# Rescheduling the convolution-weight preparation in phase A and the Winograd input transforms in phase B across the Pool, Scalar and Vector engines

A Trainium2 kernel in raw Bass, reviewed for correctness before it was run.

## The reference

~~~python
import numpy as np
import jax
import jax.numpy as jnp
def _softmax(x, axis=-1):
    return jax.nn.softmax(x, axis=axis)
def _gelu(x):
    return jax.nn.gelu(x, approximate=True)
def _silu(x):
    return jax.nn.silu(x)
def _sigmoid(x):
    return jax.nn.sigmoid(x)
def _layernorm(x, axis=-1, eps=1e-05):
    m = jnp.mean(x, axis=axis, keepdims=True)
    v = jnp.var(x, axis=axis, keepdims=True)
    return (x - m) / jnp.sqrt(v + eps)
def _scatter_add(tgt, idx, src, axis=0):
    return tgt.at[idx].add(src)
def _segment_sum(src, seg, n):
    return jax.ops.segment_sum(src, seg, n)
kernel_name = 'mk_decoder_preln_d1_seqx_r2_706232'
def setup_inputs(seed: int=0):
    np.random.seed(seed)
    _w = jnp.asarray
    def _rec_inputs():
        import jax
        import jax.numpy as jnp
        _rk = jax.random.key(seed)
        x = 0.0002417 + 0.9998 * jax.random.normal(jax.random.fold_in(_rk, 1), (1, 4096, 512), jnp.float32)
        _lenS = 4096 - jax.random.randint(jax.random.fold_in(_rk, 7), (1,), 0, max(1, 4096 // 4) + 1, jnp.int32)
        _lenS2 = 3202 - jax.random.randint(jax.random.fold_in(_rk, 8), (1,), 0, max(1, 3202 // 4) + 1, jnp.int32)
        _ctx_1024P = jax.random.normal(jax.random.fold_in(_rk, 11), (1, 16, 512), jnp.float32)
        _ctx_1024c = jax.random.dirichlet(jax.random.fold_in(_rk, 511), 0.3 * jnp.ones((16,), jnp.float32), (1, 3202))
        _ctx_1024t = jnp.einsum('bsk,bkd->bsd', _ctx_1024c, _ctx_1024P)
        _ctx_1024t = _ctx_1024t * jax.lax.rsqrt(jnp.mean(jnp.square(_ctx_1024t)) + 1e-12) * 0.953939
        ctx_1024 = 7.22013e-05 + 1.00017 * (_ctx_1024t + 0.3 * jax.random.normal(jax.random.fold_in(_rk, 611), (1, 3202, 512), jnp.float32))
        return (x, ctx_1024)
    x, ctx_1024 = _rec_inputs()
    def _L0_attn_setup():
        import jax, jax.numpy as jnp
        import numpy as np
        NUM_HEADS = 8
        ROPE_BASE = 10000.0
        def _rope(x):
            b, n, c = x.shape
            k_max = c // 2
            theta = 1.0 / ROPE_BASE ** (jnp.arange(k_max, dtype=jnp.float32) / k_max)
            angles = jnp.arange(n, dtype=jnp.float32)[:, None] * theta
            cos = jnp.cos(angles)
            sin = jnp.sin(angles)
            xr = x[..., 0::2]
            xi = x[..., 1::2]
            pr = cos * xr - sin * xi
            pi = cos * xi + sin * xr
            return jnp.concatenate([pr, pi], axis=-1)
        key = jax.random.key(seed)
        ks = jax.random.split(key, 5)
        b, n, c = (4, 2048, 512)
        x = jax.random.normal(ks[0], (b, n, c), dtype=jnp.float32)
        qk_w = jax.random.normal(ks[1], (c, 2 * c), dtype=jnp.float32) * (1.0 / np.sqrt(c))
        qk_b = jnp.zeros((2 * c,), dtype=jnp.float32)
        lepe_w = jax.random.normal(ks[2], (3, c, c), dtype=jnp.float32) * (1.0 / np.sqrt(3 * c))
        lepe_b = jnp.zeros((c,), dtype=jnp.float32)
        return {'x': x, 'qk_w': qk_w, 'qk_b': qk_b, 'lepe_w': lepe_w, 'lepe_b': lepe_b}
    _L0_attn_all = _L0_attn_setup()
    _L0_attn_in = {k: v for k, v in _L0_attn_all.items() if k in ('qk_w', 'qk_b', 'lepe_w', 'lepe_b')}
    del _L0_attn_all
    def _L0_xattn_setup():
        import jax, jax.numpy as jnp
        import numpy as np
        D_MODEL = 512
        B, S = (4, 1024)
        key = jax.random.key(seed)
        ks = jax.random.split(key, 10)
        s = 1.0 / np.sqrt(D_MODEL)
        return {'k': jax.random.normal(ks[0], (B, S, D_MODEL), jnp.float32), 'v': jax.random.normal(ks[1], (B, S, D_MODEL), jnp.float32), 'q': jax.random.normal(ks[2], (B, S, D_MODEL), jnp.float32), 'Wk': jax.random.normal(ks[3], (D_MODEL, D_MODEL), jnp.float32) * s, 'Wv': jax.random.normal(ks[4], (D_MODEL, D_MODEL), jnp.float32) * s, 'bv': jnp.zeros((D_MODEL,), jnp.float32), 'Wq': jax.random.normal(ks[5], (D_MODEL, D_MODEL), jnp.float32) * s, 'bq': jnp.zeros((D_MODEL,), jnp.float32), 'Wo': jax.random.normal(ks[6], (D_MODEL, D_MODEL), jnp.float32) * s, 'bo': jnp.zeros((D_MODEL,), jnp.float32)}
    _L0_xattn_all = _L0_xattn_setup()
    _L0_xattn_in = {k: v for k, v in _L0_xattn_all.items() if k in ('Wk', 'Wv', 'bv', 'Wq', 'bq', 'Wo', 'bo')}
    del _L0_xattn_all
    def _L0_ffn_setup():
        import jax, jax.numpy as jnp
        import numpy as np
        def _binarize(w):
            alpha = jax.lax.stop_gradient(jnp.mean(jnp.abs(w), axis=1, keepdims=True))
            bw = alpha * jnp.sign(w)
            return w + jax.lax.stop_gradient(bw - w)
        key = jax.random.key(seed)
        k1, k2, k3, k4, k5 = jax.random.split(key, 5)
        D, H = (512, 2048)
        x = jax.random.normal(k1, (64, 196, D), dtype=jnp.float32)
        w1 = jax.random.normal(k2, (H, D), dtype=jnp.float32) * 0.02
        b1 = jax.random.normal(k3, (H,), dtype=jnp.float32) * 0.02
        w2 = jax.random.normal(k4, (D, H), dtype=jnp.float32) * 0.02
        b2 = jax.random.normal(k5, (D,), dtype=jnp.float32) * 0.02
        return {'x': x, 'w1': w1, 'b1': b1, 'w2': w2, 'b2': b2}
    _L0_ffn_all = _L0_ffn_setup()
    _L0_ffn_in = {k: v for k, v in _L0_ffn_all.items() if k in ('w1', 'b1', 'w2', 'b2')}
    del _L0_ffn_all
    return {'x': x, 'ctx_1024': ctx_1024, 'L0_attn_qk_w': _L0_attn_in['qk_w'], 'L0_attn_qk_b': _L0_attn_in['qk_b'], 'L0_attn_lepe_w': _L0_attn_in['lepe_w'], 'L0_attn_lepe_b': _L0_attn_in['lepe_b'], 'L0_xattn_Wk': _L0_xattn_in['Wk'], 'L0_xattn_Wv': _L0_xattn_in['Wv'], 'L0_xattn_bv': _L0_xattn_in['bv'], 'L0_xattn_Wq': _L0_xattn_in['Wq'], 'L0_xattn_bq': _L0_xattn_in['bq'], 'L0_xattn_Wo': _L0_xattn_in['Wo'], 'L0_xattn_bo': _L0_xattn_in['bo'], 'L0_ffn_w1': _L0_ffn_in['w1'], 'L0_ffn_b1': _L0_ffn_in['b1'], 'L0_ffn_w2': _L0_ffn_in['w2'], 'L0_ffn_b2': _L0_ffn_in['b2']}
def reference(x, ctx_1024, L0_attn_qk_w, L0_attn_qk_b, L0_attn_lepe_w, L0_attn_lepe_b, L0_xattn_Wk, L0_xattn_Wv, L0_xattn_bv, L0_xattn_Wq, L0_xattn_bq, L0_xattn_Wo, L0_xattn_bo, L0_ffn_w1, L0_ffn_b1, L0_ffn_w2, L0_ffn_b2):
    import jax
    import jax.numpy as jnp
    def _L0_attn_ref(x, qk_w, qk_b, lepe_w, lepe_b):
        import jax, jax.numpy as jnp
        import numpy as np
        NUM_HEADS = 8
        ROPE_BASE = 10000.0
        def _rope(x):
            b, n, c = x.shape
            k_max = c // 2
            theta = 1.0 / ROPE_BASE ** (jnp.arange(k_max, dtype=jnp.float32) / k_max)
            angles = jnp.arange(n, dtype=jnp.float32)[:, None] * theta
            cos = jnp.cos(angles)
            sin = jnp.sin(angles)
            xr = x[..., 0::2]
            xi = x[..., 1::2]
            pr = cos * xr - sin * xi
            pi = cos * xi + sin * xr
            return jnp.concatenate([pr, pi], axis=-1)
        b, n, c = x.shape
        h = NUM_HEADS
        d = c // h
        qk = x @ qk_w + qk_b
        q, k = jnp.split(qk, 2, axis=-1)
        q = jax.nn.elu(q) + 1.0
        k = jax.nn.elu(k) + 1.0
        q_rope = _rope(q)
        k_rope = _rope(k)
        def to_heads(t):
            return t.reshape(b, n, h, d).transpose(0, 2, 1, 3)
        qh = to_heads(q)
        kh = to_heads(k)
        qr = to_heads(q_rope)
        kr = to_heads(k_rope)
        vh = to_heads(x)
        k_mean = jnp.mean(kh, axis=2, keepdims=True)
        z = 1.0 / (jnp.einsum('bhnd,bhmd->bhnm', qh, k_mean) + 1e-06)
        kv = jnp.einsum('bhnd,bhne->bhde', kr, vh) * (1.0 / jnp.sqrt(jnp.float32(n)))
        out = jnp.einsum('bhnd,bhde->bhne', qr, kv) * z
        out = out.transpose(0, 2, 1, 3).reshape(b, n, c)
        lepe = jax.lax.conv_general_dilated(x, lepe_w, window_strides=(1,), padding='SAME', dimension_numbers=('NWC', 'WIO', 'NWC')) + lepe_b
        return out + lepe
    def _L0_xattn_ref(k, v, q, Wk, Wv, bv, Wq, bq, Wo, bo):
        import jax, jax.numpy as jnp
        import numpy as np
        D_MODEL = 512
        B, S = (4, 1024)
        kp = jnp.einsum('bsd,ed->bse', k, Wk)
        vp = jnp.einsum('bsd,ed->bse', v, Wv) + bv
        qp = jnp.einsum('bsd,ed->bse', q, Wq) + bq
        scale = 1.0 / jnp.sqrt(jnp.float32(kp.shape[-1]))
        scores = jnp.einsum('bqd,bkd->bqk', qp, kp) * scale
        probs = jax.nn.softmax(scores, axis=-1)
        ctx = jnp.einsum('bqk,bkd->bqd', probs, vp)
        return jnp.einsum('bqd,ed->bqe', ctx, Wo) + bo
    def _L0_ffn_ref(x, w1, b1, w2, b2):
        import jax, jax.numpy as jnp
        import numpy as np
        def _binarize(w):
            alpha = jax.lax.stop_gradient(jnp.mean(jnp.abs(w), axis=1, keepdims=True))
            bw = alpha * jnp.sign(w)
            return w + jax.lax.stop_gradient(bw - w)
        bw1 = _binarize(w1)
        h = jnp.einsum('bsd,hd->bsh', x, bw1) + b1
        h = jax.nn.gelu(h, approximate=False)
        bw2 = _binarize(w2)
        out = jnp.einsum('bsh,dh->bsd', h, bw2) + b2
        return out
    x = x + _L0_attn_ref(_layernorm(x, axis=-1), L0_attn_qk_w, L0_attn_qk_b, L0_attn_lepe_w, L0_attn_lepe_b)
    x = x + _L0_xattn_ref(ctx_1024, ctx_1024, _layernorm(x, axis=-1), L0_xattn_Wk, L0_xattn_Wv, L0_xattn_bv, L0_xattn_Wq, L0_xattn_bq, L0_xattn_Wo, L0_xattn_bo)
    x = x + _L0_ffn_ref(_layernorm(x, axis=-1), L0_ffn_w1, L0_ffn_b1, L0_ffn_w2, L0_ffn_b2)
    return x
_drawn_inputs = setup_inputs
def setup_inputs(seed=0):
    import zlib
    import numpy as np
    out = dict(_drawn_inputs(seed))
    spreads = {'L0_attn_qk_b': (0.0, 0.763),
     'L0_attn_lepe_b': (0.0, 0.1),
     'L0_xattn_bv': (0.0, 0.1),
     'L0_xattn_bq': (0.0, 0.522),
     'L0_xattn_bo': (0.0, 0.1)}
    factors = {'L0_ffn_b1': 8.0, 'L0_ffn_b2': 4.657}
    for name, (base, spread) in spreads.items():
        noise = np.random.default_rng([zlib.crc32(name.encode()), seed]).standard_normal(out[name].shape)
        drawn = base * np.exp(spread * noise) if base else spread * noise
        out[name] = jnp.asarray(drawn.astype(out[name].dtype))
    for name, factor in factors.items():
        out[name] = (out[name] * factor).astype(out[name].dtype)
    return out
~~~

## The kernel before

This version passed the check below.

Parts that the change does not touch are left out, as marked.

~~~python
from contextlib import ExitStack
import concourse.bass as bass
from concourse import mybir
F32 = mybir.dt.float32
F16 = mybir.dt.float16
ALU = mybir.AluOpType
ACT = mybir.ActivationFunctionType
AX_X = mybir.AxisListType.X
P = 128
N, C, M, H = 4096, 512, 3202, 2048
T = 512
NB = N // T
SUB = T // P
CT = C // P
HT = H // P
KT = M // P
KX = M - KT * P
NH = 8
DH = C // NH
HALF = C // 2
PAIRS = T // 2
HALO = T + 2
EDGE = 16
EPS = 1e-5
WS = 32.0
SCALE = float(C) ** -0.5
HEAD = 32
RING = 5
HELD = 4
LAG = 3
def build(nc, d):
    with ExitStack() as ctx:
        def sb(name, cols, dt=F32):
            return ctx.enter_context(nc.sbuf_tensor(name, [P, cols], dt))
        heads = []
        def sem(name, owner):
            s = ctx.enter_context(nc.semaphore(name))
# ... lines 38 to 43 left out
        bank = [ctx.enter_context(nc.psum_tensor(f"bank{i}", [P, 512], F32)) for i in range(8)]
# ... lines 45 to 65 left out
        ARENA = 51240
# ... lines 67 to 112 left out
        class Norm:
# ... lines 114 to 124 left out
            def vector_moments(self, dve, n, par, i):
                s0 = n * 8
                dve.wait_ge(self.loaded[par], 16 * i + 16)
                for s in range(SUB):
                    last = nc.vector.bn_stats(stats_v[:, s, :], self.x[par][:, s, :])
                last.then_inc(self.step, 1)
                dve.wait_ge(self.step, HEAD + s0 + 1)
                nc.vector.memset(ve[:, :], EPS)
                for s in range(SUB):
                    last = nc.vector.bn_aggr(mv_v[:, s, :], stats_v[:, s, :])
                last.then_inc(self.step, 1)
                dve.wait_ge(self.step, HEAD + s0 + 2)
                nc.vector.tensor_tensor(ve[:, :], mv_v[:, :, 1], ve[:, :], ALU.add).then_inc(self.step, 1)
            def vector_rstd(self, dve, n):
                s0 = n * 8
                dve.wait_ge(self.sd, HEAD + n + 1)
                nc.vector.reciprocal(r0[:, :], sd[:, :]).then_inc(self.step, 1)
                dve.wait_ge(self.step, HEAD + s0 + 4)
                nc.vector.tensor_tensor(r1[:, :], r0[:, :], r0[:, :], ALU.mult).then_inc(self.step, 1)
                dve.wait_ge(self.step, HEAD + s0 + 5)
                nc.vector.tensor_tensor(r1[:, :], r1[:, :], ve[:, :], ALU.mult).then_inc(self.step, 1)
                dve.wait_ge(self.step, HEAD + s0 + 6)
                nc.vector.tensor_scalar(r1[:, :], r1[:, :], -0.5, 1.5, ALU.mult, ALU.add).then_inc(self.step, 1)
                dve.wait_ge(self.step, HEAD + s0 + 7)
                nc.vector.tensor_tensor(rstd[:, :], r0[:, :], r1[:, :], ALU.mult).then_inc(self.step, 1)
                dve.wait_ge(self.step, HEAD + s0 + 8)
            def vector_xn(self, par):
                for s in range(SUB):
                    nc.vector.tensor_scalar(self.xn[par][:, s, :], self.x[par][:, s, :], mv_v[:, s, 0:1],
                                            rstd[:, s:s + 1], ALU.subtract, ALU.mult).then_inc(self.xn_ready, 1)
            def scalar_sd(self, act, n):
                act.wait_ge(self.step, HEAD + n * 8 + 3)
                nc.scalar.activation(sd[:, :], ve[:, :], ACT.Sqrt).then_inc(self.sd, 1)
            def tensor_turn(self, pe, n, par):
# ... lines 159 to 168 left out
            def vector_lo(self, dve, n, par):
                for j in range(CT):
                    dve.wait_ge(self.hi, HEAD + n * 4 + j + 1)
                    nc.vector.tensor_tensor(self.xT[par][1][:, j, :], bank[4 + j][:, :],
                                            self.xT[par][0][:, j, :], ALU.subtract).then_inc(self.lo, 1)
        a = Carve()
        a_wraw = a.f32(CT, C)
# ... lines 176 to 190 left out
        A_END = 30720
# ... lines 192 to 208 left out
        A = Norm("a", a_x, a_xn, a_xT, a_xload)
# ... lines 210 to 223 left out
        CONV_BANKS = (4, 5, 7, 4, 5, 7, 4, 5)
# ... lines 225 to 418 left out
        CH = M // T
# ... lines 420 to 431 left out
        def _(sp):
# ... lines 433 to 445 left out
            sp.dma_start(a_x[1], one(x_v, 1)).then_inc(a_xload[1], 16)
            sp.dma_start(b_lraw, d["lepe_w"].rearrange("(j p) n -> p j n", p=P)).then_inc(b_wload, 16)
            sp.wait_ge(a_consts, HEAD + 1)
            for v in xT_v:
# ... lines 450 to 487 left out
            def body_b(i, last):
                for u in range(2):
                    n = 2 * i + u
                    if last and u == 0:
                        sp.wait_ge(b_wlo, HEAD + 4 * CT)
                        for k, name in enumerate(("xk", "xq")):
                            sp.dma_start(s_raw[k], rows(name)).then_inc(s_wload, 16)
# ... lines 495 to 530 left out
            def body_c(i, last):
                for u in range(2):
                    n = 2 * i + u
                    if not (last and u):
                        sp.wait_ge(c_store[1 - u], HEAD + 16 * (i + u))
                        load_c(n + 1, 1 - u)
                    if last and u:
                        sp.wait_ge(c_qk, HEAD + KT * NB)
                        sp.dma_start(d_x[0], one(x2_v, 0)).then_inc(d_load[0], 16)
# ... lines 540 to 549 left out
            def body_d(i, last):
                for u in range(2):
                    n = 2 * i + u
                    if not (last and u):
                        sp.wait_ge(d_store[1 - u], HEAD + 16 * (i + u))
                        load_d(n + 1, 1 - u)
# ... lines 556 to 560 left out
            for u in range(2):
                sp.wait_ge(d_store[u], HEAD + 16 * NB // 2)
        @block.gpsimd
        def _(pool):
            nc.gpsimd.memset(zeros16, 0.0).then_inc(a_consts, 1)
            start("pool", pool)
            nc.gpsimd.memset(ident[:, :], 0.0).then_inc(a_eye, 1)
            nc.gpsimd.memset(ones[:, :], 1.0).then_inc(a_eye, 1)
            pool.wait_ge(a_eye, HEAD + 2)
            nc.gpsimd.affine_select(out=ident[:, :], in_=ident[:, :], compare_op=ALU.not_equal, fill=1.0,
                                    base=0, pattern=[[-1, P]], channel_multiplier=1).then_inc(a_eye, 1)
            def pair_loop(body):
                with pool.Fori(0, NB // 2 - 1) as i:
                    body(i, False)
                body(NB // 2 - 1, True)
            pool.wait_ge(b_wload, 16)
            def mix_taps(j):
                g = [tile_of(b_lraw, tap * CT + j) for tap in range(3)]
                pool.wait_ge(b_wlo, HEAD + 4 * j)
                nc.gpsimd.tensor_tensor(b_mix[:, 0, :], g[0], g[2], ALU.add).then_inc(b_mixed, 1)
                pool.wait_ge(b_mixed, HEAD + 2 * j + 1)
                nc.gpsimd.tensor_tensor(b_mix[:, 1, :], b_mix[:, 0, :], g[1], ALU.subtract)
                nc.gpsimd.tensor_tensor(g[1], b_mix[:, 0, :], g[1], ALU.add).then_inc(b_mixed, 1)
            def body_a(i, last):
                for u in range(2):
                    n = 2 * i + u
                    if u == 0:
                        mix_taps(i)
                    pool.wait_ge(a_tabs[u], 32 * i + 32)
                    for t in range(SUB):
                        pool.wait_ge(a_kdone, HEAD + 4 * n + t + 1)
                        pool.wait_ge(a_krdone, HEAD + 4 * n + t - 1)
                        k2 = a_k[t].rearrange("p (h c) -> p h c", h=2)
                        tab = a_cos[u][:, t, :].rearrange("p (o c) -> p o c", o=1).to_broadcast([P, 2, HALF])
                        nc.gpsimd.tensor_tensor(a_rc[t % 2].rearrange("p (h c) -> p h c", h=2), k2, tab, ALU.mult)
                        nc.gpsimd.tensor_tensor(a_rs[t % 2][:, 0:HALF], a_k[t][:, HALF:C], a_sin[u][:, t, :], ALU.mult)
                        nc.gpsimd.tensor_tensor(a_rs[t % 2][:, HALF:C], a_k[t][:, 0:HALF], a_sin[u][:, t, :],
                                                ALU.mult).then_inc(a_rot, 1)
            pair_loop(body_a)
            after_a(pool)
            def add_xT(n):
                pool.wait_ge(b_xT_load, 32 * n + 32)
                pool.wait_ge(b_vd, HEAD + 2 * n)
                nc.gpsimd.tensor_tensor(b_x32, b_xT[0], b_xT[1], ALU.add).then_inc(b_sum, 4)
            def transform(n, k):
                pool.wait_ge(b_sum, HEAD + 4 * n + 4)
                pool.wait_ge(b_vlo, HEAD + 4 * n + k - 1)
                left, right = ((d0, d2), (d3, d1))[k - 2]
                nc.gpsimd.tensor_tensor(b_v32[k % 2], left, right, ALU.subtract).then_inc(b_vp, 1)
            add_xT(0)
            transform(0, 2)
            pool.wait_ge(b_lowload, 32)
            def body_b(i, last):
                for u in range(2):
                    n = 2 * i + u
                    transform(n, 3)
                    pool.wait_ge(f_add, HEAD + n)
                    pool.dma_start(f_raw, d["ffn_w"][bass.ds(n, 1)].rearrange("g p n -> (g p) n")).then_inc(f_load, 16)
                    pool.wait_ge(b_load[u], 48 * i + 48)
                    for t in range(SUB):
                        nc.gpsimd.tensor_tensor(b_x[u][:, t, :], b_x[u][:, t, :], b_lrow, ALU.add).then_inc(b_xb, 1)
                    pool.wait_ge(b_qdone, HEAD + 4 * n + 4)
                    pool.wait_ge(b_rope, HEAD + 2 * n)
                    pool.wait_ge(b_aps, HEAD + 4 * n)
                    nc.gpsimd.tensor_tensor(b_oc, b_q[:, 2:4, :], b_cos[u], ALU.mult)
                    nc.gpsimd.tensor_tensor(b_es, b_q[:, 0:2, :], b_sin[u], ALU.mult).then_inc(b_mpool, 1)
                    if not (last and u):
                        add_xT(n + 1)
                        transform(n + 1, 2)
            pair_loop(body_b)
            after_s(pool)
            def body_c(i, last):
                for u in range(2):
                    n = 2 * i + u
                    pool.wait_ge(Cn.xn_ready, HEAD + 4 * n + 4)
                    for t in range(SUB):
                        nc.gpsimd.tensor_tensor(c_x[u][:, t, :], c_x[u][:, t, :], attn_row[:, :], ALU.add).then_inc(c_xb, 1)
                    pool.wait_ge(c_rs, HEAD + n)
                    for t in range(1, KT):
                        pool.wait_ge(c_exp, HEAD + KT * n + t + 1)
                        if t == 1:
                            nc.gpsimd.tensor_tensor(c_sum, c_S[:, 0, :], c_S[:, 1, :], ALU.add).then_inc(c_add, 1)
                        else:
                            pool.wait_ge(c_add, HEAD + (KT - 1) * n + t - 1)
                            nc.gpsimd.tensor_tensor(c_sum, c_sum, c_S[:, t, :], ALU.add).then_inc(c_add, 1)
            pair_loop(body_c)
            pool.wait_ge(d_bload, 16)
            def body_d(i, last):
                for u in range(2):
                    n = 2 * i + u
                    pool.wait_ge(Dn.xn_ready, HEAD + 4 * n + 4)
                    for t in range(SUB):
                        nc.gpsimd.tensor_tensor(d_x[u][:, t, :], d_x[u][:, t, :], d_b2, ALU.add).then_inc(d_xb, 1)
            pair_loop(body_d)
        @block.scalar
        def _(act):
# ... lines 657 to 662 left out
            A.scalar_sd(act, 0)
            act.wait_ge(a_wload, 48)
            for j in range(CT):
                nc.scalar.activation(a_w[0][:, j, :], a_wraw[:, j, :], ACT.Copy, scale=WS).then_inc(a_whi, 1)
            A.scalar_hi(act, 0, 0)
            A.scalar_sd(act, 1)
            def hi_of(out, src, scale, signal):
                nc.scalar.activation(out, src, ACT.Copy, scale=scale).then_inc(signal, 1)
            def taps_hi(j, k):
                act.wait_ge(b_mixed, HEAD + 2 * j + 2)
                src = (tile_of(b_lraw, CT + j), b_mix[:, 1, :], tile_of(b_lraw, j), tile_of(b_lraw, 2 * CT + j))[k]
                hi_of(tile_of(b_lw[0], k * CT + j), src, WS / 2 if k < 2 else WS, b_whi)
            def act_a(n, t):
                act.wait_ge(a_predone, HEAD + 4 * n + t + 1)
                act.wait_ge(a_kdone, HEAD + 4 * n + t - 1)
                nc.scalar.activation(a_exp[t % 2], a_pre[t % 2], ACT.Exp)
                nc.scalar.activation(a_relu[t % 2], a_pre[t % 2], ACT.Relu).then_inc(a_acts, 1)
            act_a(0, 0)
            act_a(0, 1)
            def body_a(i, last):
                for u in range(2):
                    n = 2 * i + u
                    more = not (last and u)
                    act_a(n, 2)
                    if more:
                        act.wait_ge(a_kps, HEAD + 4 * n)
                        act.wait_ge(a_store[1 - u], HEAD + 32 * (i + u))
                        A.scalar_hi(act, n + 1, 1 - u)
                    if not last:
                        taps_hi(i, 2 * u)
                        taps_hi(i, 2 * u + 1)
                    elif u == 0:
                        for k in range(4):
                            taps_hi(i, k)
                    else:
                        act.wait_ge(b_qload, 16)
                        for j in range(CT):
                            hi_of(b_w[0][:, j, :], b_wraw[:, j, :], WS, b_qwhi)
                    act_a(n, 3)
                    if not last:
                        A.scalar_sd(act, n + 2)
                    if more:
                        act_a(n + 1, 0)
                        act_a(n + 1, 1)
            pair_loop(body_a)
            after_a(act)
            act.wait_ge(b_lowload, 32)
            def v_hi(n, k):
                if k < 2:
                    act.wait_ge(b_vd, HEAD + 2 * n + k + 1)
                else:
                    act.wait_ge(b_vp, HEAD + 2 * n + k - 1)
                act.wait_ge(b_mps, HEAD + 8 * n + 2 * k - 6)
                nc.scalar.activation(b_V[k][0], b_v32[k % 2], ACT.Copy).then_inc(b_vhi, 1)
            for k in range(3):
                v_hi(0, k)
            def body_b(i, last):
                for u in range(2):
                    n = 2 * i + u
                    v_hi(n, 3)
                    for t in range(4):
                        act.wait_ge(b_qps, HEAD + 4 * n + t + 1)
                        act.wait_ge(b_qdone, HEAD + 4 * n + t - 1)
                        nc.scalar.activation(b_exp[t % 2], bank[t % 2][:, :], ACT.Exp, bias=b_bq[:, t:t + 1], scale=1 / WS)
                        nc.scalar.activation(b_relu[t % 2], bank[t % 2][:, :], ACT.Relu, bias=b_bq[:, t:t + 1],
                                             scale=1 / WS).then_inc(b_acts, 1)
                    act.wait_ge(f_store, HEAD + 16 * n)
                    act.wait_ge(f_load, 16 * n + 16)
                    nc.scalar.activation(f_signs, f_raw, ACT.Sign).then_inc(f_sign, 1)
                    nc.scalar.activation(f_raw, f_raw, ACT.Abs).then_inc(f_abs, 1)
                    act.wait_ge(f_sign, HEAD + n + 1)
                    act.dma_start(d["signs"][bass.ds(n, 1)].rearrange("g p n -> (g p) n"), f_signs).then_inc(f_store, 16)
                    if not (last and u):
                        for k in range(3):
                            v_hi(n + 1, k)
            pair_loop(body_b)
            after_b(act)
            for m in range(8):
                act.wait_ge(s_prod, HEAD + m + 1 + (m > 3))
                dst = s_A if m < 4 else s_B
                nc.scalar.activation(dst[0][:, m % 4, :], bank[m % 4][:, :], ACT.Copy, scale=WS).then_inc(s_hi, 1)
                if m == 3:
                    act.wait_ge(s_prod, HEAD + 5)
                    nc.scalar.activation(s_u[:, :, 0], bank[6][:, 0:4], ACT.Copy, scale=WS).then_inc(s_hi, 1)
# ... lines 747 to 763 left out
            def body_s(i, last):
                for u in range(2):
                    n = 2 * i + u
                    kprime_hi(n, T)
                    ctx_hi(n + 1, 1 - u, i + u, M - CH * T if last and u else T)
                    vprime_hi(n, 4)
            with act.Fori(0, CH // 2 - 1) as i:
# ... lines 771 to 779 left out
            def evac_scores(n):
                for t in range(KT):
                    act.wait_ge(c_qk, HEAD + KT * n + t + 1)
                    act.wait_ge(c_lo, HEAD + KT * n + t + 1 - KT)
                    act.wait_ge(c_add, HEAD + (KT - 1) * n + t + 1 - KT + (1 if t == 0 else 0))
                    nc.scalar.activation(c_S[:, t, :], bank[4 + t % 3][:, :], ACT.Identity,
                                         bias=key_bias[:, t:t + 1]).then_inc(c_s, 1)
# ... lines 787 to 818 left out
            def body_d(i, last):
                for u in range(2):
                    n = 2 * i + u
                    more = not (last and u)
                    for t in range(HT):
                        if more and t == 8:
                            Dn.scalar_sd(act, n + 1)
                        act.wait_ge(d_hps, HEAD + HT * n + t + 1)
# ... lines 827 to 833 left out
        def _(dve):
# ... lines 835 to 839 left out
            def lo_part(out, src, hi, scale):
                return nc.vector.scalar_tensor_tensor(out=out, in0=src, scalar=scale, in1=hi,
                                                      op0=ALU.mult, op1=ALU.subtract)
            A.vector_stats(dve, 0, 0, 0)
            A.vector_xn(0)
# ... lines 845 to 849 left out
            def pre_a(n, t):
                dve.wait_ge(a_kps, HEAD + 4 * n + t + 1)
                dve.wait_ge(a_acts, HEAD + 4 * n + t - 1)
                nc.vector.scalar_tensor_tensor(out=a_pre[t % 2], in0=bank[t % 2][:, :], scalar=1 / WS,
                                               in1=a_bias, op0=ALU.mult, op1=ALU.add).then_inc(a_predone, 1)
            def elu_a(n, t):
                dve.wait_ge(a_acts, HEAD + 4 * n + t + 1)
                dve.wait_ge(a_kvdone, HEAD + 4 * n + t - 3)
                nc.vector.scalar_tensor_tensor(out=a_k[t], in0=a_exp[t % 2], scalar=1.0, in1=a_relu[t % 2],
                                               op0=ALU.min, op1=ALU.add).then_inc(a_kdone, 1)
            def rope_a(n, t):
                dve.wait_ge(a_rot, HEAD + 4 * n + t + 1)
                nc.vector.tensor_tensor(a_kr[t][:, 0:HALF], a_rc[t % 2][:, 0:HALF], a_rs[t % 2][:, 0:HALF], ALU.subtract)
                nc.vector.tensor_tensor(a_kr[t][:, HALF:C], a_rc[t % 2][:, HALF:C], a_rs[t % 2][:, HALF:C],
                                        ALU.add).then_inc(a_krdone, 1)
            def taps_lo(j, k):
                dve.wait_ge(b_whi, HEAD + 4 * j + k + 1)
                src = (tile_of(b_lraw, CT + j), b_mix[:, 1, :], tile_of(b_lraw, j), tile_of(b_lraw, 2 * CT + j))[k]
                lo_part(tile_of(b_lw[1], k * CT + j), src, tile_of(b_lw[0], k * CT + j),
                        WS / 2 if k < 2 else WS).then_inc(b_wlo, 1)
            A.vector_moments(dve, 1, 1, 0)
            pre_a(0, 0)
            A.vector_rstd(dve, 1)
            elu_a(0, 0)
            pre_a(0, 1)
            def body_a(i, last):
                for u in range(2):
                    n = 2 * i + u
                    more = not (last and u)
                    if more:
                        dve.wait_ge(a_kvdone, HEAD + 4 * n)
# ... lines 881 to 890 left out
                    elu_a(n, 3)
                    if not last:
                        A.vector_moments(dve, n + 2, u, i + 1)
                    if more:
                        pre_a(n + 1, 0)
                    rope_a(n, 3)
                    if not last:
                        A.vector_rstd(dve, n + 2)
                    if more:
                        elu_a(n + 1, 0)
                        pre_a(n + 1, 1)
                    if not last:
                        taps_lo(i, 2 * u)
                        taps_lo(i, 2 * u + 1)
                    elif u == 0:
                        for k in range(4):
                            taps_lo(i, k)
                    else:
                        dve.wait_ge(b_qload, 16)
                        for j in range(CT):
                            dve.wait_ge(b_qwhi, HEAD + j + 1)
                            lo_part(b_w[1][:, j, :], b_wraw[:, j, :], b_w[0][:, j, :], WS).then_inc(b_qwlo, 1)
            pair_loop(body_a)
            after_a(dve)
            kv_ps = bank[2][:, :].rearrange("p (t c) -> p t c", t=4)
            nc.vector.memset(b_kv, 0.0).then_inc(b_kvset, 1)
            nc.vector.memset(b_km, 0.0).then_inc(b_kvset, 1)
            dve.wait_ge(b_kvset, HEAD + 2)
            for h in range(2):
                o = h * DH
                nc.vector.tensor_scalar(b_kv[o:o + DH, :, o:o + DH], kv_ps[o:o + DH, :, o:o + DH],
                                        float(N) ** -0.5, None, ALU.mult)
            for g in range(4):
                for t in range(4):
                    last = nc.vector.tensor_scalar(b_km[32 * g:32 * g + 32, t, 4 * (t % 2) + g:4 * (t % 2) + g + 1],
                                                   bank[3][32 * g:32 * g + 32, t:t + 1], 1.0 / N, None, ALU.mult)
            last.then_inc(b_kvset, 1)
            for u in range(2):
                nc.vector.memset(f_sum[u], 0.0).then_inc(b_kvset, 1)
            dve.wait_ge(b_kvset, HEAD + 5)
            def transform(n, k):
                dve.wait_ge(b_sum, HEAD + 4 * n + 4)
                nc.vector.tensor_tensor(b_v32[k], d2, d1, (ALU.add, ALU.subtract)[k]).then_inc(b_vd, 1)
            def v_lo(n, k):
                dve.wait_ge(b_vhi, HEAD + 4 * n + k + 1)
                nc.vector.tensor_tensor(b_V[k][1], b_v32[k % 2], b_V[k][0], ALU.subtract).then_inc(b_vlo, 1)
            def transforms(n):
                transform(n, 0)
                transform(n, 1)
                v_lo(n, 0)
                v_lo(n, 1)
            def gather(n, u, k):
                dve.wait_ge(b_mps, HEAD + 8 * n + k + 1)
                if k < 2:
                    dve.wait_ge(b_xb, HEAD + 4 * n + 4)
                else:
                    dve.wait_ge(b_mev, HEAD + 8 * n + k - 1)
                if k == 4:
                    dve.wait_ge(b_aadd, HEAD + 4 * n + 4)
                signs = ((1, 1), (1, -1), (1, 0), (0, 1))[k // 2]
                for e in range(2):
                    if signs[e]:
                        tile = b_x[u][:, 2 * (k % 2) + e, :]
                        last_op = nc.vector.scalar_tensor_tensor(out=tile, in0=bank[CONV_BANKS[k]][:, :],
                                                                 scalar=signs[e] / WS, in1=tile, op0=ALU.mult,
                                                                 op1=ALU.add)
                last_op.then_inc(b_mev, 1)
            transforms(0)
            v_lo(0, 2)
            def body_b(i, last):
                for u in range(2):
                    n = 2 * i + u
                    v_lo(n, 3)
                    dve.wait_ge(b_load[u], 48 * i + 48)
                    dve.wait_ge(b_zps, HEAD + n)
                    dve.wait_ge(b_mpool, HEAD + n)
                    for t in range(4):
                        dve.wait_ge(b_acts, HEAD + 4 * n + t + 1)
                        nc.vector.scalar_tensor_tensor(out=b_q[:, t, :], in0=b_exp[t % 2], scalar=1.0, in1=b_relu[t % 2],
                                                       op0=ALU.min, op1=ALU.add).then_inc(b_qdone, 1)
                    dve.wait_ge(b_qdone, HEAD + 4 * n + 4)
                    dve.wait_ge(b_aps, HEAD + 4 * n)
                    nc.vector.tensor_tensor(b_ec, b_q[:, 0:2, :], b_cos[u], ALU.mult)
                    nc.vector.tensor_tensor(b_os, b_q[:, 2:4, :], b_sin[u], ALU.mult).then_inc(b_mdve, 1)
                    dve.wait_ge(b_mdve, HEAD + n + 1)
                    nc.vector.tensor_tensor(b_qr[:, 0:2, :], b_ec, b_os, ALU.subtract).then_inc(b_rope, 1)
                    gather(n, u, 0)
                    dve.wait_ge(b_mpool, HEAD + n + 1)
                    nc.vector.tensor_tensor(b_qr[:, 2:4, :], b_oc, b_es, ALU.add).then_inc(b_rope, 1)
                    gather(n, u, 1)
                    dve.wait_ge(b_zps, HEAD + n + 1)
                    nc.vector.tensor_scalar(b_den, bank[6][:, 0:SUB * NH].rearrange("p (s h) -> p s h", s=SUB), 1e-6,
                                            None, ALU.add).then_inc(b_zstep, 1)
                    dve.wait_ge(b_zstep, HEAD + 2 * n + 1)
                    nc.vector.reciprocal(b_z, b_den).then_inc(b_zstep, 1)
                    gather(n, u, 2)
                    gather(n, u, 3)
                    dve.wait_ge(b_zstep, HEAD + 2 * n + 2)
                    dve.wait_ge(b_mev, HEAD + 8 * n + 4)
                    for t in range(SUB):
# ... lines 991 to 995 left out
                        if t == 1:
                            dve.wait_ge(f_abs, HEAD + n + 1)
                            dve.wait_ge(f_add, HEAD + n - 1)
                            nc.vector.tensor_tensor(f_sum[u], f_sum[u], f_raw, ALU.add).then_inc(f_add, 1)
                        dve.wait_ge(b_tstep, HEAD + 4 * n + t + 1)
                        nc.vector.tensor_tensor(b_x[u][:, t, :], b_x[u][:, t, :], b_t[t % 2], ALU.add).then_inc(b_aadd, 1)
                    gather(n, u, 4)
                    gather(n, u, 5)
                    if not (last and u):
                        transforms(n + 1)
                    gather(n, u, 6)
                    if not (last and u):
                        v_lo(n + 1, 2)
                    gather(n, u, 7)
            pair_loop(body_b)
            dve.wait_ge(s_wload, 5 * 16)
            after_b(dve)
            for j in range(4):
                last = nc.vector.tensor_scalar(s_bvw[:, j, :], ones[:, :], s_bv[:, j:j + 1], None, ALU.mult)
            last.then_inc(s_bvw_ok, 1)
            for m in range(8):
                dve.wait_ge(s_hi, HEAD + m + 1 + (m > 3))
                dst = s_A if m < 4 else s_B
                lo_part(dst[1][:, m % 4, :], bank[m % 4][:, :], dst[0][:, m % 4, :], WS).then_inc(s_lo, 1)
                if m == 3:
# ... lines 1021 to 1029 left out
            dve.wait_ge(s_prod, HEAD + 10)
            nc.vector.tensor_tensor(attn_row[:, :], bank[7][:, :], attn_row[:, :], ALU.add).then_inc(f_alpha, 1)
            def ctx_lo(n, u, w):
                for j in range(CT):
                    dve.wait_ge(s_chi, HEAD + 4 * n + j + 1)
                    nc.vector.tensor_tensor(s_ctxp[u][1][:, j, 0:w], s_ctx[u][:, j, 0:w], s_ctxp[u][0][:, j, 0:w],
                                            ALU.subtract).then_inc(s_clo, 1)
            def kprime_lo(n, w):
                for j in range(CT):
# ... lines 1039 to 1049 left out
            def bias(n, nt):
                dve.wait_ge(s_bps, HEAD + n + 1)
                for q in range(nt):
                    last = nc.vector.tensor_reduce(s_kb[:, q:q + 1], bank[6][:, 2 * q:2 * q + 2], AX_X, ALU.add)
                last.then_inc(s_kbs, 1)
                dve.wait_ge(s_kbs, HEAD + 2 * n + 1)
# ... lines 1056 to 1082 left out
            def maximum(n):
# ... lines 1084 to 1091 left out
                nc.vector.tensor_reduce(c_ts, bank[5][:, 0:SUB * 2 * KX].rearrange("p (s h k) -> p s k h", s=SUB, h=2),
                                        AX_X, ALU.add).then_inc(c_tstep, 1)
                dve.wait_ge(c_tstep, HEAD + 7 * n + 1)
                nc.vector.tensor_tensor(c_ts, c_ts,
                                        tail_bias[:, :].rearrange("p (o k) -> p o k", o=1).to_broadcast([P, SUB, KX]),
                                        ALU.add).then_inc(c_tstep, 1)
                dve.wait_ge(c_tstep, HEAD + 7 * n + 2)
                nc.vector.tensor_reduce(c_tmax, c_ts, AX_X, ALU.max).then_inc(c_tstep, 1)
# ... lines 1100 to 1109 left out
                nc.vector.tensor_tensor(c_td, c_ts,
                                        c_mcol.rearrange("p (s o) -> p s o", o=1).to_broadcast([P, SUB, KX]),
                                        ALU.subtract).then_inc(c_tstep, 1)
                dve.wait_ge(c_mps, HEAD + n + 1)
                nc.vector.tensor_copy(c_mb, bank[7][:, :]).then_inc(c_mbd, 1)
                dve.wait_ge(c_mbd, HEAD + n + 1)
            def sub(t):
                nc.vector.tensor_tensor(c_S[:, t, :], c_S[:, t, :], c_mb, ALU.subtract).then_inc(c_sub, 1)
            def split(n, t):
                dve.wait_ge(c_exp, HEAD + KT * n + t + 1)
                dve.wait_ge(c_pv, HEAD + KT * n + t - RING + 1)
                nc.vector.tensor_copy(c_ph[t % RING], c_S[:, t, :]).then_inc(c_hi, 1)
                dve.wait_ge(c_hi, HEAD + KT * n + t + 1)
                nc.vector.tensor_tensor(c_pl[t % RING], c_S[:, t, :], c_ph[t % RING], ALU.subtract).then_inc(c_lo, 1)
            def first(n):
                sub(0)
                sub(1)
                split(n, 0)
            def tail(n):
# ... lines 1129 to 1132 left out
                nc.vector.tensor_copy(c_t3[:, :, KX:2 * KX], c_th)
                nc.vector.tensor_tensor(c_t3[:, :, 2 * KX:3 * KX], c_tp, c_th, ALU.subtract).then_inc(c_tstep, 1)
                nc.vector.tensor_reduce(c_tsum, c_tp, AX_X, ALU.add).then_inc(c_tstep, 1)
            def finish(n, u):
                dve.wait_ge(c_rs, HEAD + n + 1)
                dve.wait_ge(c_tstep, HEAD + 7 * n + 7)
                nc.vector.tensor_tensor(c_den, bank[6][:, 0:SUB], c_tsum, ALU.add).then_inc(c_ri, 1)
                dve.wait_ge(c_ri, HEAD + 2 * n + 1)
                nc.vector.reciprocal(c_rinv, c_den).then_inc(c_ri, 1)
                dve.wait_ge(c_ri, HEAD + 2 * n + 2)
                dve.wait_ge(c_xb, HEAD + 4 * n + 4)
                for q in range(SUB):
                    nc.vector.scalar_tensor_tensor(out=c_x[u][:, q, :], in0=bank[q][:, :], scalar=c_rinv[:, q:q + 1],
                                                   in1=c_x[u][:, q, :], op0=ALU.mult, op1=ALU.add).then_inc(c_x2, 1)
            maximum(0)
            first(0)
# ... lines 1149 to 1170 left out
            def body_d(i, last):
                for u in range(2):
                    n = 2 * i + u
                    more = not (last and u)
                    for t in range(HT):
# ... lines 1176 to 1181 left out
                        dve.wait_ge(d_ghi, HEAD + HT * n + t + 1)
                        nc.vector.tensor_tensor(d_gl[:, t, :], d_g[t % 2], d_gh[:, t, :], ALU.subtract).then_inc(d_glo, 1)
                        if more and t == 7:
                            Dn.vector_stats(dve, n + 1, 1 - u, i + u)
# ... lines 1186 to 1189 left out
                    for q in range(SUB):
                        dve.wait_ge(d_ops, HEAD + 4 * n + q + 1)
                        nc.vector.tensor_tensor(d_t[q % 2], bank[q][:, :], alpha2_row[:, :], ALU.mult).then_inc(d_ts, 1)
                        dve.wait_ge(d_ts, HEAD + 4 * n + q + 1)
                        nc.vector.tensor_tensor(d_x[u][:, q, :], d_t[q % 2], d_x[u][:, q, :], ALU.add).then_inc(d_out, 1)
            pair_loop(body_d)
        @block.tensor
        def _(pe_block):
# ... lines 1198 to 1246 left out
            def conv(n, k):
                if k == 0:
                    pe_block.wait_ge(b_mev, HEAD + 8 * n - 1)
                elif k != 2:
                    pe_block.wait_ge(b_mev, HEAD + 8 * n + (0 if k == 1 else k - 2))
                if k % 2 == 0:
                    pe_block.wait_ge(b_vlo, HEAD + 4 * n + k // 2 + 1)
# ... lines 1254 to 1269 left out
            def body_b(i, last):
                for u in range(2):
                    n = 2 * i + u
                    pe_block.wait_ge(b_xT_load, 32 * n + 32)
                    for t in range(4):
# ... lines 1275 to 1278 left out
                        mm.then_inc(b_qps, 1)
                    pe_block.wait_ge(b_wlo, HEAD + 4 * CT)
                    conv(n, 0)
                    conv(n, 1)
                    pe_block.wait_ge(b_kvset, HEAD + 3)
                    pe_block.wait_ge(b_qdone, HEAD + 4 * n + 4)
                    for t in range(SUB):
# ... lines 1286 to 1421 left out
            def body_c(i, last):
                for u in range(2):
# ... lines 1424 to 1451 left out
                    pv(n, KT - 1)
                    pe_block.wait_ge(c_s, HEAD + KT * n + KT + (KT if more else 0))
                    if not more:
                        pe_block.wait_ge(Dn.lo, HEAD + 4)
# ... lines 1456 to 1492 left out
def kernel(x, ctx_1024, L0_attn_qk_w, L0_attn_qk_b, L0_attn_lepe_w, L0_attn_lepe_b, L0_xattn_Wk, L0_xattn_Wv,
# ... lines 1494 to 1525 left out
    d = {k: nc.dram_tensor(k, v.shape, mybir.dt.from_np(v.dtype), kind="ExternalInput").ap() for k, v in arrays.items()}
    for name, shape, dt in (("x1", (N, C), F32), ("x2", (N, C), F32), ("xT_hi", (C, N + 2 * EDGE), F16), ("xT_lo", (C, N + 2 * EDGE), F16),
                            ("signs", (8, P, 4 * C), F16)):
        d[name] = nc.dram_tensor(name, shape, dt, kind="Internal").ap()
    d["out"] = nc.dram_tensor("out", (N, C), F32, kind="ExternalOutput").ap()
# ... lines 1531 to 1534 left out
~~~

## The change

The change spreads the tap mixing over the first three sub-tiles of each even block, so that Pool serves the key rotation first. The two raw taps are split before the two mixed ones, which lets Scalar start without waiting for Pool and gives every trip the same two taps per half. In phase B, transforms 2 and 3 and their hi/lo splits move from the block boundary into the block, transform 3 and its splits behind the query work that is on the critical path. The `f_raw` load is issued earlier, and the `f_sum` memsets move behind the first transforms.

~~~diff
--- before.py
+++ after.py
@@ -572,21 +572,22 @@
             def pair_loop(body):
                 with pool.Fori(0, NB // 2 - 1) as i:
                     body(i, False)
                 body(NB // 2 - 1, True)
-            pool.wait_ge(b_wload, 16)
-            def mix_taps(j):
+            def mix_taps(j, step):
                 g = [tile_of(b_lraw, tap * CT + j) for tap in range(3)]
-                pool.wait_ge(b_wlo, HEAD + 4 * j)
-                nc.gpsimd.tensor_tensor(b_mix[:, 0, :], g[0], g[2], ALU.add).then_inc(b_mixed, 1)
-                pool.wait_ge(b_mixed, HEAD + 2 * j + 1)
-                nc.gpsimd.tensor_tensor(b_mix[:, 1, :], b_mix[:, 0, :], g[1], ALU.subtract)
-                nc.gpsimd.tensor_tensor(g[1], b_mix[:, 0, :], g[1], ALU.add).then_inc(b_mixed, 1)
+                if step == 0:
+                    pool.wait_ge(b_wload, 16)
+                    nc.gpsimd.tensor_tensor(b_mix[:, 0, :], g[0], g[2], ALU.add).then_inc(b_mixed, 1)
+                if step == 1:
+                    pool.wait_ge(b_wlo, HEAD + 4 * j)
+                    pool.wait_ge(b_mixed, HEAD + 2 * j + 1)
+                    nc.gpsimd.tensor_tensor(b_mix[:, 1, :], b_mix[:, 0, :], g[1], ALU.subtract)
+                if step == 2:
+                    nc.gpsimd.tensor_tensor(g[1], b_mix[:, 0, :], g[1], ALU.add).then_inc(b_mixed, 1)
             def body_a(i, last):
                 for u in range(2):
                     n = 2 * i + u
-                    if u == 0:
-                        mix_taps(i)
                     pool.wait_ge(a_tabs[u], 32 * i + 32)
                     for t in range(SUB):
                         pool.wait_ge(a_kdone, HEAD + 4 * n + t + 1)
                         pool.wait_ge(a_krdone, HEAD + 4 * n + t - 1)
@@ -595,8 +596,10 @@
                         nc.gpsimd.tensor_tensor(a_rc[t % 2].rearrange("p (h c) -> p h c", h=2), k2, tab, ALU.mult)
                         nc.gpsimd.tensor_tensor(a_rs[t % 2][:, 0:HALF], a_k[t][:, HALF:C], a_sin[u][:, t, :], ALU.mult)
                         nc.gpsimd.tensor_tensor(a_rs[t % 2][:, HALF:C], a_k[t][:, 0:HALF], a_sin[u][:, t, :],
                                                 ALU.mult).then_inc(a_rot, 1)
+                        if u == 0:
+                            mix_taps(i, t)
             pair_loop(body_a)
             after_a(pool)
             def add_xT(n):
                 pool.wait_ge(b_xT_load, 32 * n + 32)
@@ -607,27 +610,26 @@
                 pool.wait_ge(b_vlo, HEAD + 4 * n + k - 1)
                 left, right = ((d0, d2), (d3, d1))[k - 2]
                 nc.gpsimd.tensor_tensor(b_v32[k % 2], left, right, ALU.subtract).then_inc(b_vp, 1)
             add_xT(0)
-            transform(0, 2)
             pool.wait_ge(b_lowload, 32)
             def body_b(i, last):
                 for u in range(2):
                     n = 2 * i + u
-                    transform(n, 3)
                     pool.wait_ge(f_add, HEAD + n)
                     pool.dma_start(f_raw, d["ffn_w"][bass.ds(n, 1)].rearrange("g p n -> (g p) n")).then_inc(f_load, 16)
+                    transform(n, 2)
                     pool.wait_ge(b_load[u], 48 * i + 48)
                     for t in range(SUB):
                         nc.gpsimd.tensor_tensor(b_x[u][:, t, :], b_x[u][:, t, :], b_lrow, ALU.add).then_inc(b_xb, 1)
                     pool.wait_ge(b_qdone, HEAD + 4 * n + 4)
                     pool.wait_ge(b_rope, HEAD + 2 * n)
                     pool.wait_ge(b_aps, HEAD + 4 * n)
                     nc.gpsimd.tensor_tensor(b_oc, b_q[:, 2:4, :], b_cos[u], ALU.mult)
                     nc.gpsimd.tensor_tensor(b_es, b_q[:, 0:2, :], b_sin[u], ALU.mult).then_inc(b_mpool, 1)
+                    transform(n, 3)
                     if not (last and u):
                         add_xT(n + 1)
-                        transform(n + 1, 2)
             pair_loop(body_b)
             after_s(pool)
             def body_c(i, last):
                 for u in range(2):
@@ -668,9 +670,11 @@
             A.scalar_sd(act, 1)
             def hi_of(out, src, scale, signal):
                 nc.scalar.activation(out, src, ACT.Copy, scale=scale).then_inc(signal, 1)
             def taps_hi(j, k):
-                act.wait_ge(b_mixed, HEAD + 2 * j + 2)
+                act.wait_ge(b_wload, 16)
+                if k < 2:
+                    act.wait_ge(b_mixed, HEAD + 2 * j + 2)
                 src = (tile_of(b_lraw, CT + j), b_mix[:, 1, :], tile_of(b_lraw, j), tile_of(b_lraw, 2 * CT + j))[k]
                 hi_of(tile_of(b_lw[0], k * CT + j), src, WS / 2 if k < 2 else WS, b_whi)
             def act_a(n, t):
                 act.wait_ge(a_predone, HEAD + 4 * n + t + 1)
@@ -687,15 +691,11 @@
                     if more:
                         act.wait_ge(a_kps, HEAD + 4 * n)
                         act.wait_ge(a_store[1 - u], HEAD + 32 * (i + u))
                         A.scalar_hi(act, n + 1, 1 - u)
-                    if not last:
-                        taps_hi(i, 2 * u)
-                        taps_hi(i, 2 * u + 1)
-                    elif u == 0:
-                        for k in range(4):
-                            taps_hi(i, k)
-                    else:
+                    for k in ((2, 3), (0, 1))[u]:
+                        taps_hi(i, k)
+                    if last and u:
                         act.wait_ge(b_qload, 16)
                         for j in range(CT):
                             hi_of(b_w[0][:, j, :], b_wraw[:, j, :], WS, b_qwhi)
                     act_a(n, 3)
@@ -713,15 +713,16 @@
                 else:
                     act.wait_ge(b_vp, HEAD + 2 * n + k - 1)
                 act.wait_ge(b_mps, HEAD + 8 * n + 2 * k - 6)
                 nc.scalar.activation(b_V[k][0], b_v32[k % 2], ACT.Copy).then_inc(b_vhi, 1)
-            for k in range(3):
-                v_hi(0, k)
+            v_hi(0, 0)
+            v_hi(0, 1)
             def body_b(i, last):
                 for u in range(2):
                     n = 2 * i + u
-                    v_hi(n, 3)
                     for t in range(4):
+                        if t == 2:
+                            v_hi(n, 2)
                         act.wait_ge(b_qps, HEAD + 4 * n + t + 1)
                         act.wait_ge(b_qdone, HEAD + 4 * n + t - 1)
                         nc.scalar.activation(b_exp[t % 2], bank[t % 2][:, :], ACT.Exp, bias=b_bq[:, t:t + 1], scale=1 / WS)
                         nc.scalar.activation(b_relu[t % 2], bank[t % 2][:, :], ACT.Relu, bias=b_bq[:, t:t + 1],
@@ -731,11 +732,12 @@
                     nc.scalar.activation(f_signs, f_raw, ACT.Sign).then_inc(f_sign, 1)
                     nc.scalar.activation(f_raw, f_raw, ACT.Abs).then_inc(f_abs, 1)
                     act.wait_ge(f_sign, HEAD + n + 1)
                     act.dma_start(d["signs"][bass.ds(n, 1)].rearrange("g p n -> (g p) n"), f_signs).then_inc(f_store, 16)
+                    v_hi(n, 3)
                     if not (last and u):
-                        for k in range(3):
-                            v_hi(n + 1, k)
+                        v_hi(n + 1, 0)
+                        v_hi(n + 1, 1)
             pair_loop(body_b)
             after_b(act)
             for m in range(8):
                 act.wait_ge(s_prod, HEAD + m + 1 + (m > 3))
@@ -862,9 +864,9 @@
                 nc.vector.tensor_tensor(a_kr[t][:, 0:HALF], a_rc[t % 2][:, 0:HALF], a_rs[t % 2][:, 0:HALF], ALU.subtract)
                 nc.vector.tensor_tensor(a_kr[t][:, HALF:C], a_rc[t % 2][:, HALF:C], a_rs[t % 2][:, HALF:C],
                                         ALU.add).then_inc(a_krdone, 1)
             def taps_lo(j, k):
-                dve.wait_ge(b_whi, HEAD + 4 * j + k + 1)
+                dve.wait_ge(b_whi, HEAD + 4 * j + (k + 2) % 4 + 1)
                 src = (tile_of(b_lraw, CT + j), b_mix[:, 1, :], tile_of(b_lraw, j), tile_of(b_lraw, 2 * CT + j))[k]
                 lo_part(tile_of(b_lw[1], k * CT + j), src, tile_of(b_lw[0], k * CT + j),
                         WS / 2 if k < 2 else WS).then_inc(b_wlo, 1)
             A.vector_moments(dve, 1, 1, 0)
@@ -898,15 +900,11 @@
                         A.vector_rstd(dve, n + 2)
                     if more:
                         elu_a(n + 1, 0)
                         pre_a(n + 1, 1)
-                    if not last:
-                        taps_lo(i, 2 * u)
-                        taps_lo(i, 2 * u + 1)
-                    elif u == 0:
-                        for k in range(4):
-                            taps_lo(i, k)
-                    else:
+                    for k in ((2, 3), (0, 1))[u]:
+                        taps_lo(i, k)
+                    if last and u:
                         dve.wait_ge(b_qload, 16)
                         for j in range(CT):
                             dve.wait_ge(b_qwhi, HEAD + j + 1)
                             lo_part(b_w[1][:, j, :], b_wraw[:, j, :], b_w[0][:, j, :], WS).then_inc(b_qwlo, 1)
@@ -924,11 +922,8 @@
                 for t in range(4):
                     last = nc.vector.tensor_scalar(b_km[32 * g:32 * g + 32, t, 4 * (t % 2) + g:4 * (t % 2) + g + 1],
                                                    bank[3][32 * g:32 * g + 32, t:t + 1], 1.0 / N, None, ALU.mult)
             last.then_inc(b_kvset, 1)
-            for u in range(2):
-                nc.vector.memset(f_sum[u], 0.0).then_inc(b_kvset, 1)
-            dve.wait_ge(b_kvset, HEAD + 5)
             def transform(n, k):
                 dve.wait_ge(b_sum, HEAD + 4 * n + 4)
                 nc.vector.tensor_tensor(b_v32[k], d2, d1, (ALU.add, ALU.subtract)[k]).then_inc(b_vd, 1)
             def v_lo(n, k):
@@ -955,17 +950,20 @@
                                                                  scalar=signs[e] / WS, in1=tile, op0=ALU.mult,
                                                                  op1=ALU.add)
                 last_op.then_inc(b_mev, 1)
             transforms(0)
-            v_lo(0, 2)
+            for u in range(2):
+                nc.vector.memset(f_sum[u], 0.0).then_inc(b_kvset, 1)
+            dve.wait_ge(b_kvset, HEAD + 5)
             def body_b(i, last):
                 for u in range(2):
                     n = 2 * i + u
-                    v_lo(n, 3)
                     dve.wait_ge(b_load[u], 48 * i + 48)
                     dve.wait_ge(b_zps, HEAD + n)
                     dve.wait_ge(b_mpool, HEAD + n)
                     for t in range(4):
+                        if t == 2:
+                            v_lo(n, 2)
                         dve.wait_ge(b_acts, HEAD + 4 * n + t + 1)
                         nc.vector.scalar_tensor_tensor(out=b_q[:, t, :], in0=b_exp[t % 2], scalar=1.0, in1=b_relu[t % 2],
                                                        op0=ALU.min, op1=ALU.add).then_inc(b_qdone, 1)
                     dve.wait_ge(b_qdone, HEAD + 4 * n + 4)
@@ -977,8 +975,9 @@
                     gather(n, u, 0)
                     dve.wait_ge(b_mpool, HEAD + n + 1)
                     nc.vector.tensor_tensor(b_qr[:, 2:4, :], b_oc, b_es, ALU.add).then_inc(b_rope, 1)
                     gather(n, u, 1)
+                    v_lo(n, 3)
                     dve.wait_ge(b_zps, HEAD + n + 1)
                     nc.vector.tensor_scalar(b_den, bank[6][:, 0:SUB * NH].rearrange("p (s h) -> p s h", s=SUB), 1e-6,
                                             None, ALU.add).then_inc(b_zstep, 1)
                     dve.wait_ge(b_zstep, HEAD + 2 * n + 1)
@@ -1003,10 +1002,8 @@
                     gather(n, u, 5)
                     if not (last and u):
                         transforms(n + 1)
                     gather(n, u, 6)
-                    if not (last and u):
-                        v_lo(n + 1, 2)
                     gather(n, u, 7)
             pair_loop(body_b)
             dve.wait_ge(s_wload, 5 * 16)
             after_b(dve)
~~~

## The check

The check is the build for the chip, then a run in the instruction-level simulator with its race detector on. The run must end, and the outputs must be finite and agree with the reference within bounds. The ways it can end:

A. it passes
B. a data race: two accesses to the same memory (SBUF, PSUM or DRAM) that nothing orders, a PSUM bank conflict among them
C. a semaphore race: a wait that different increments can meet, or an increment or clear that is not ordered with a wait and can change what the wait sees
D. deadlock or hang: instructions wait on each other for ever, whether the build finds the cycle, the simulator stops, or the run times out
E. NaN or inf turns up in an output or on the way
F. wrong values: finite, but they differ from the reference by more than the check allows
G. a read of memory that was never written or still holds another tile's data, or an access out of bounds
H. the build refuses the kernel: no space, an operand or instruction that the hardware rules do not allow, or a check of the builder such as low-precision accumulation
I. the chip stops the program with an error

## The review, before the run

**Tap mixing, `b_mix` and the middle tap.** Step 0 no longer waits on `b_wlo`, but it writes only `b_mix[:, 0, :]`, which Pool alone reads (steps 1 and 2). The write over trip j-1's reads is same-engine write-after-read. The old code already relied on that for `g[1]`.

Step 1 overwrites `b_mix[:, 1, :]`, which Scalar and Vector read. It keeps `wait_ge(b_wlo, HEAD + 4 * j)`, so all four lo parts of j-1 are done. `b_mixed` rises by 1 at step 0 and 1 at step 2, so `2j+1` and `2j+2` still fit. The signal on step 2 also covers step 1, which is earlier in Pool order, as before.

**Raw taps.** For k = 2, 3 Scalar reads tiles `j` and `2*CT+j`, which nobody modifies. It now waits on `b_wload` itself. Vector inherits that order through `b_whi`.

**`b_whi` order.** Scalar emits 2, 3, 0, 1. `(k + 2) % 4 + 1` gives 1, 2, 3, 4 in that order. Four trips give 16 increments, matching `b_wlo >= HEAD + 4 * CT` in PE and SP.

**Phase A cycles.** Pool step 1 in block 2i needs `taps_lo(i-1, 1)`, which Vector runs at the end of block 2i-1. Scalar's k = 0 in block 2i+1 needs Pool's t = 2 of block 2i. Both point backwards. In the last half, taps 0 and 1 precede the `b_qload` wait on both engines, so an SP wait on `b_wlo` could not close a loop.

**`b_v32[0]` and `b_v32[1]`.**
- Pool `transform(n, 2)` and `transform(n, 3)` wait for `b_vlo` 4n+1 and 4n+2, that is `v_lo(n, 0)` and `v_lo(n, 1)`. Those had waited for Scalar.
- Vector's `transform(n+1, 0/1)` comes after `v_lo(n, 2)` and `v_lo(n, 3)` in program order.
- The hi sequence stays 0, 1, 2, 3 per block, and so does the lo sequence. Hence `4n+k+1` on `b_vhi` and `4n+k//2+1` on `b_vlo` remain exact.

**`b_V`.** `v_hi` keeps `8n+2k-6` on `b_mps`, which is the second convolution of V[k] in block n-1.

**`b_x32`.** `add_xT(n+1)` follows `transform(n, 3)` on Pool and waits `b_vd >= 2(n+1)` for Vector.

**Phase B cycles.**
- Scalar at t = 2 waits for Pool `transform(n, 2)`. That needs `f_add >= n` and `b_vlo >= 4n+1`, both from Vector's block n-1.
- `v_lo(n, 3)` waits for `v_hi(n, 3)`, then Pool `transform(n, 3)`, then `b_qdone 4n+4`. Vector has already produced that count.
- Before `v_lo(n, 3)`, gathers 0 and 1 need only convolutions 0 and 1 and `b_xb`, whose Pool work needs, of the two Pool transforms, only `transform(n, 2)`.
- Convolutions 4 and 6 wait for `b_vlo` 4n+3 and 4n+4, which arrive before gathers 4 and 6.
- `transforms(n+1)` needs `b_mps` 8n+2 and 8n+4 through Scalar, which convolutions 1 and 3 supply. No cycle is found in the visible order.

**`f_sum` and `b_kvset`.** PE's `HEAD + 3` still means the kv and k-mean writes. Counts 4 and 5 follow, and Vector waits for 5 before accumulating.

**`f_raw`.** `f_add >= n` frees it in every block after the first. At n = 0 the DMA was formerly behind `b_vlo >= 2`. Now only `after_a(pool)`, `add_xT(0)` and `b_lowload` precede it.

**Least trust.** Two orderings lost their implicit cover, and the hidden arena layout decides whether that matters.
- If `f_raw` overlaid `b_wraw`, `b_mix` or `b_lraw`, the first load could meet Vector's last lo parts. `taps_lo(3, 0)` and `taps_lo(3, 1)` now run after the last `a_krdone`.
- `transform(7, 3)` now follows the last `b_mpool`. An SP preload that took `b_mpool` or `b_qdone` as "transforms finished" would race.

The visible preload into `s_raw` waits on `b_wlo` 16, which is sound. `b_lowload` suggests that phase-B buffers sit in the low region guarded by `after_a`.

PSUM banks, shapes and arithmetic are unchanged, so numerics, NaN and build rules carry little risk.

A 0.74, B 0.13, C 0.02, D 0.05, E 0.01, F 0.02, G 0.01, H 0.01, I 0.01

Forecast: A

## The result

The version failed with a data race.

~~~text
RaceCondition: Single-core race (core 0)
WRITE(arena) without proper synchronization with prior op READ(arena) which is Pool instruction #130, but this WRITE is only synchronized with Pool instructions through #123.
Prior Instruction I-717 :  PL TensorTensor wait:S[b_vlo]>=R[Pool_tmp_714] out=[dt.float32@arena_set+7176:[[51240, 128], [1, 1024]]] in=[dt.float32@arena_set+4099:[[51240, 128], [514, 4], [2, 256]], dt.float32@arena_set+4097:[[51240, 128], [514, 4], [2, 256]]] op=AluOpType.subtract  update:S[b_vp]++1
Current Instruction I-730 :  PL TensorTensor out=[dt.float32@arena_set+4096:[[51240, 128], [1, 2056]]] in=[dt.float16@arena_set+94208:[[102480, 128], [1, 2056]], dt.float16@arena_set+96264:[[102480, 128], [1, 2056]]] op=AluOpType.add  update:S[b_sum]+=4
~~~

## The repair

A later version passed the same check. Against the failing version:

~~~diff
--- before.py
+++ after.py
@@ -598,18 +598,19 @@
                         nc.gpsimd.tensor_tensor(a_rs[t % 2][:, HALF:C], a_k[t][:, 0:HALF], a_sin[u][:, t, :],
                                                 ALU.mult).then_inc(a_rot, 1)
                         if u == 0:
                             mix_taps(i, t)
             pair_loop(body_a)
             after_a(pool)
             def add_xT(n):
                 pool.wait_ge(b_xT_load, 32 * n + 32)
                 pool.wait_ge(b_vd, HEAD + 2 * n)
+                pool.wait_ge(b_vp, HEAD + 2 * n)
                 nc.gpsimd.tensor_tensor(b_x32, b_xT[0], b_xT[1], ALU.add).then_inc(b_sum, 4)
             def transform(n, k):
                 pool.wait_ge(b_sum, HEAD + 4 * n + 4)
                 pool.wait_ge(b_vlo, HEAD + 4 * n + k - 1)
                 left, right = ((d0, d2), (d3, d1))[k - 2]
                 nc.gpsimd.tensor_tensor(b_v32[k % 2], left, right, ALU.subtract).then_inc(b_vp, 1)
             add_xT(0)
             pool.wait_ge(b_lowload, 32)
             def body_b(i, last):
~~~

## Why

**What collided.** The current instruction writes 2056 fp32 elements from `arena_set+4096`, with two fp16 inputs, `ALU.add`, and `S[b_sum]+=4`. That is `add_xT`, so `b_x32` spans elements 4096 to 6151.

The prior instruction subtracts a view at 4097 from one at 4099, that is `b_x32` offsets +1 and +3, and signals `b_vp`. That is `transform(n, 3)` with `(d3, d1)`. Its last read is 4099 + 3·514 + 2·255 = 6151, inside the same buffer. So `add_xT(n+1)` overwrites `b_x32` while nothing shows that Pool's own `transform(n, 3)` has finished reading it. The checker does not accept Pool program order for this pair.

**Why the old version was ordered.** `add_xT(n)` waits only for `b_xT_load` and `b_vd >= HEAD + 2 * n`, and `b_vd` counts Vector's transforms alone. Pool's reads were covered by a chain through other engines:

1. `transform(n, 3)` raised `b_vp` at the head of the block.
2. Scalar's `v_hi(n, 3)` waited on it and raised `b_vhi`.
3. Vector's `v_lo(n, 3)` stood at the head of Vector's block, before the four `b_qdone` increments.
4. Pool then waited `b_qdone >= HEAD + 4 * n + 4` before `b_oc`, and only later ran `add_xT(n + 1)`.

**What the change broke.** `transform(n, 3)` now stands after that `b_qdone` wait, directly in front of `add_xT(n + 1)`. A wait cannot cover an instruction issued after it. `v_lo(n, 3)` also moved behind `gather(n, u, 1)`, past the `b_qdone` increments. The one wait between the two Pool instructions that concerns `b_x32` is `b_vd >= HEAD + 2(n+1)`, raised by Vector's `transform(n, 0)` and `transform(n, 1)`.

**The numbers agree.** Counting only the `tensor_tensor` instructions backwards from `transform(n, 3)` as #130, `b_es` is #129, `b_oc` #128, the four `b_lrow` adds #127 to #124, and `transform(n, 2)` #123. That last one still has the indirect cover, because `v_lo(n, 2)` sits at `t == 2`, before the third `b_qdone` increment. "Only synchronized … through #123" is what the code predicts.

**The repair.** It is one line, `pool.wait_ge(b_vp, HEAD + 2 * n)` in `add_xT`. Each block raises `b_vp` twice, so `add_xT(n + 1)` waits for 2n+2: both Pool transforms of block n have completed. The increments come earlier in Pool order, so the wait cannot deadlock. At `add_xT(0)` it asks for no increments. It cures the missing order by waiting on the readers' own completion. The repair contains nothing else.

**Not settled.** The message does not name the loop trip. The old `mix_taps` read `g[1]` and then wrote it in consecutive Pool instructions, and that version passed. There read and write use the same access pattern, while here they differ; whether that is the checker's criterion is not shown. The overlays named in the review under "Least trust" drew no report in the repaired version's passing run.

## On a chip

No harm on a chip is shown. The Trainium skill's "GPSIMD Engine Reference" says that each Pool core starts the next instruction once its share of the previous one is finished, and the hazard it measured is a read of partitions that a different core wrote. Both instructions here are ordinary elementwise operations that stay within their own partitions, so by that page each core should finish its reads before it overwrites them, and possibly only the checker objects; this was not run on a chip.

## The review in hindsight

The review missed the fault at this step: "`add_xT(n+1)` follows `transform(n, 3)` on Pool and waits `b_vd >= 2(n+1)` for Vector." It named the right two instructions, then took Pool program order as enough for Pool's read against Pool's write.

The same assumption appears under tap mixing, where "The old code already relied on that for `g[1]`" was used as evidence. That precedent has identical access patterns on both sides. The pair on `b_x32` does not.

Visible lines showed the gap. In the printed lines only Scalar's `v_hi` waited on `b_vp`, and by those lines Pool could learn in time for `add_xT(n + 1)` that `transform(n, 3)` had finished only by way of `v_hi(n, 3)`, a signal that follows it (through `v_lo(n, 3)`, or through `b_acts`) and a later Pool wait such as the one on Vector's `b_qdone`. The diff moves `transform(n, 3)` below `pool.wait_ge(b_qdone, HEAD + 4 * n + 4)`, which was that wait. The review traced these edges for cycles but, for the reuse of `b_x32`, did not look for a signal that tells Pool its own reads have finished.

It gave B 0.13, but for possible overlays in the hidden arena layout and for SP preloads, not for this buffer.

## What to carry to other kernels

When an instruction is moved later on its engine, list every wait that stood between its old place and the next overwrite of what it reads; a wait it has moved past no longer covers it. Order between two instructions of one engine may rest on a chain through other engines that no comment mentions, so trace the completion signal back to the engine that reuses the buffer. This checker can reject a same-engine write after read without such a chain, and one accepted pair does not clear another with different access patterns. A direct wait on the reader's own completion semaphore survives a later move better than a roundabout chain.
